# A change to a kernel

A Trainium2 kernel in raw Bass for eight cores. Each change is traced through the code before it is run; then its result is given, and at the end why.

## The inputs

From the reference program:

~~~python
kernel_name = 'mk_recurrent_d1_jaxref_1024_1e9bef'
~~~

The reference program's inputs, by name, type and shape, before any split over the cores:

~~~text
L0_attn_x: float32 [16, 2048, 1024]
L0_attn_Wq: float32 [1024, 1024]
L0_attn_Wk: float32 [1024, 1024]
L0_attn_Wv: float32 [1024, 2048]
L0_attn_Wg: float32 [1024, 2048]
L0_attn_Wo: float32 [2048, 1024]
L0_attn_gn_weight: float32 [512]
L0_ffn_w_gate: int32 [3072, 1024]
L0_ffn_w_up: int32 [3072, 1024]
L0_ffn_w_down: int32 [1024, 3072]
~~~

## The kernel

This version passes the check below.

~~~python
import numpy as np
import ml_dtypes
import concourse.bass as bass
import concourse.mybir as mybir
from concourse.bass_utils import run_bass_kernel_spmd
BF = ml_dtypes.bfloat16
F32 = mybir.dt.float32
BF16 = mybir.dt.bfloat16
I32 = mybir.dt.int32
AF = mybir.ActivationFunctionType
ALU = mybir.AluOpType
NCORE = 8
SEQ = 2
T = 2048
D = 1024
H = 4
DV = 512
KC = D // 128
HID = 3072
HM = HID // 128
NB = 4
NCH = 16
EPS = 1e-5
Q127 = 1.0 / 127.0
SQRT2 = 1.4142135623730951
MAGIC = float(0x5F3759DF)
GAMMAS = [1.0 - 2.0 ** (-5.0 - h) for h in range(H)]
GC = [g ** 128 for g in GAMMAS]
class Sem:
    def __init__(self, nc, name):
        self.h = nc.alloc_semaphore(name)
        self.n = 0
class Lane:
    def __init__(self):
        self.q = []
        self.seen = {}
    def wait(self, *toks):
        for tok in toks:
            if tok is None:
                continue
            sem, v = tok
            if v <= 0 or self.seen.get(sem, 0) >= v:
                continue
            self.seen[sem] = v
            self.q.append((None, sem, v))
    def do(self, fn, sem=None, k=1):
        self.q.append((fn, sem, k))
        if sem is None:
            return None
        sem.n += k
        return (sem, sem.n)
    def replay(self, eng):
        for fn, sem, k in self.q:
            if fn is None:
                eng.wait_ge(sem.h, k)
            else:
                ins = fn(eng)
                if sem is not None:
                    ins.then_inc(sem.h, k)
def _host_consts():
    f = np.arange(128, dtype=np.float64)
    inv_freq = 1.0 / (10000.0 ** (2.0 * f / 256.0))
    ang = np.outer(inv_freq, np.arange(T, dtype=np.float64))
    cosb = np.cos(ang).astype(BF)
    sinb = np.sin(ang).astype(BF)
    j = np.arange(128)
    idm = np.zeros((128, 256), dtype=np.float64)
    idm[:, 0:128] = np.eye(128)
    idm[:, 128:256] = (j[None, :] >= j[:, None])
    sml = np.zeros((128, 8), dtype=np.float64)
    for h in range(H):
        sml[:, h] = GAMMAS[h] ** (127.0 - j)
        c = GAMMAS[h] ** (j + 1.0) / 16.0
        sml[:, 4 + h] = 1024.0 * EPS / (c * c)
    return cosb, sinb, idm.astype(BF), sml.astype(np.float32)
def build_nc():
    nc = bass.Bass("TRN2", target_bir_lowering=False)
    DT = nc.dram_tensor
    x_d = DT("x", [SEQ * T, D], F32, kind="ExternalInput")
    wq_d = DT("wq", [H, 128, 2048], F32, kind="ExternalInput")
    wk_d = DT("wk", [H, 128, 2048], F32, kind="ExternalInput")
    wv_d = DT("wv", [H, 128, 4096], F32, kind="ExternalInput")
    wg_d = DT("wgt", [H, 128, 4096], F32, kind="ExternalInput")
    wo_d = DT("wo", [128, 16 * D], F32, kind="ExternalInput")
    gn_d = DT("gn", [128, 4], F32, kind="ExternalInput")
    fgw_d = DT("fgw", [HM, 128, D], I32, kind="ExternalInput")
    fuw_d = DT("fuw", [HM, 128, D], I32, kind="ExternalInput")
    fdw_d = DT("fdw", [128, HM * D], I32, kind="ExternalInput")
    cos_d = DT("cosb", [128, T], BF16, kind="ExternalInput")
    sin_d = DT("sinb", [128, T], BF16, kind="ExternalInput")
    idm_d = DT("idm", [128, 256], BF16, kind="ExternalInput")
    sml_d = DT("sml", [128, 8], F32, kind="ExternalInput")
    wgu_bf = DT("wgu_bf", [HM, 128, 2048], BF16, kind="Internal")
    og_sp = DT("og_sp", [SEQ * NCH, 128, 2048], BF16, kind="Internal")
    out_d = DT("out", [SEQ * T, D], F32, kind="ExternalOutput")
    base = (nc.sbuf_base + 31) // 32 * 32
    room = (nc.sbuf_usable_end - base) // 32 * 32
    nc.alloc_sbuf_tensor("arena", [128, room // 2], BF16)
    pos = [base]
    def at(name, cols, dt, offset):
        return nc.alloc_sbuf_tensor_at(name, [128, cols], dt, offset=offset)
    def take(nbytes):
        o = pos[0]
        pos[0] += (nbytes + 31) // 32 * 32
        assert pos[0] <= base + room, (pos[0], base + room)
        return o
    def new(name, cols, dt):
        return at(name, cols, dt, take(cols * (4 if dt == F32 else 2)))
    cos_sb = new("cos_sb", T, BF16)
    sin_sb = new("sin_sb", T, BF16)
    idm_sb = new("idm_sb", 256, BF16)
    sml_sb = new("sml_sb", 8, F32)
    gn_sb = new("gn_sb", 4, F32)
    ss_sb = new("ss_sb", 4, F32)
    st_sb = new("st_sb", 2 * 12, F32)
    mv_sb = new("mv_sb", 2 * 2, F32)
    nl_sb = new("nl_sb", 2 * 4, F32)
    nr_sb = new("nr_sb", 4 * 4, F32)
    xnT = new("xnT", KC * T, BF16)
    o_wo = take(32768)
    wo_sb = at("wo_sb", 16 * D, BF16, o_wo)
    xa = at("xa", 8 * D, F32, o_wo)
    r1 = take(24576)
    wgu = at("wgu", 6 * 2048, BF16, r1)
    r2 = take(49152)
    wd_sb = at("wd_sb", HM * D, BF16, r2)
    WB = []
    for nm, o in (("A", r1), ("B", r2), ("C", r2 + 24576)):
        WB.append((at("wq" + nm, 2048, BF16, o), at("wk" + nm, 2048, BF16, o + 4096),
                   at("wv" + nm, 4096, BF16, o + 8192), at("wg" + nm, 4096, BF16, o + 16384)))
    r3 = take(24576)
    hT = at("hT", HM * 512, BF16, r3)
    BL = []
    for i in range(2):
        o = r3 + 12288 * i
        BL.append((at(f"qT{i}", 1024, BF16, o), at(f"kT{i}", 1024, BF16, o + 2048),
                   at(f"vt{i}", 2048, BF16, o + 4096), at(f"gg{i}", 2048, BF16, o + 8192)))
    z1 = take(8192)
    ogl = at("ogl", 2 * 2048, BF16, z1)
    Sb = [at("S0", 1024, BF16, z1), at("S1", 1024, BF16, z1 + 2048)]
    eraw = at("eraw", 2 * 1024, BF16, z1 + 4096)
    z2 = take(8192)
    ropeA = at("ropeA", 1024, BF16, z2)
    ropeB = at("ropeB", 1024, BF16, z2 + 2048)
    og = at("og", 4 * 512, BF16, z2 + 4096)
    z3 = take(4096)
    ktok = at("ktok", 2 * 1024, BF16, z3)
    ox = [at("ox0", D, F32, z3), at("ox1", D, F32, z2), at("ox2", D, F32, z2 + 4096)]
    z4 = take(4096)
    g2 = at("g2", D, F32, z4)
    atm = at("atm", 2 * 128, BF16, z4)
    dump = at("dump", 512, BF16, z4 + 512)
    st0 = at("st0", 4 * 12, F32, z4 + 1536)
    mv0 = at("mv0", 4 * 2, F32, z4 + 1536 + 256)
    nl0 = at("nl0", 20, F32, z4 + 1536 + 320)
    sg = new("sg", 3 * 512, BF16)
    xl = new("xl", 2 * D, F32)
    xn = new("xn", 2 * D, BF16)
    ring = [nc.alloc_psum_tensor(f"R{i}", [128, 512], F32) for i in range(4)]
    OA = nc.alloc_psum_tensor("OA", [128, 1024], F32)
    U = nc.alloc_psum_tensor("U", [128, 1024], F32)
    S = {n: Sem(nc, n) for n in (
        "pe act dve poolc const gn wo0 wgH "
        "xl0 xl1 xa0 xa1 xa2 xa3 xa4 xa5 xa6 xa7 ox0 ox1 ox2 st0 st1 st2 "
        "ogs0 ogs1 ogs2 ogs3 kt0 kt1 xt0 xt1 xt2 xt3 ogl0 ogl1 cs0 cs1 cs2 cs3 "
        "wgu0 wgu1 wgu2 wgu3 wgu4 wgu5 wdb wdc pc0 pc1 pc2 pc3 "
        "wqA wkA wvA wgA wqB wkB wvB wgB wqC wkC wvC wgC").split()}
    PE, ACT, DVE, POOL, SP = Lane(), Lane(), Lane(), Lane(), Lane()
    sPE, sACT, sDVE, sPC = S["pe"], S["act"], S["dve"], S["poolc"]
    def dma(lane, sem, out, in_):
        return lane.do(lambda e: e.dma_start(out=out, in_=in_), sem, 16)
    def dma_t(sem, out, in_):
        return SP.do(lambda e: e.dma_start_transpose(out=out, in_=in_), sem, 16)
    ring_free = [None] * 4
    ring_i = [0]
    free = {"U": None, ("O", 0): None, ("O", 1): None}
    g2_free = [None]
    w_tok = {}
    w_use = [None] * 3
    w_half = [None]
    xn_tok = {}
    xl_tok, xl_free = [None] * 2, [None] * 2
    xn_free = [None] * 2
    blk_free = [dict(q=None, k=None, v=None, g=None) for _ in range(2)]
    rope_tok, v_tok, g_tok = {}, {}, {}
    rope_last = [None]
    ox_tok, ox_free = [None] * 3, [None] * 3
    kt_tok, kt_free = {}, [None] * 2
    eraw_free = [None] * 2
    t_const = [None]
    gn_tok = [None]
    def consts():
        for o_, i_ in ((idm_sb, idm_d), (sml_sb, sml_d)):
            t_const[0] = dma(SP, S["const"], o_[:, :], i_[:, :])
    def gn_load():
        gn_tok[0] = dma(SP, S["gn"], gn_sb[:, :], gn_d[:, :])
    cs_tok = [None] * NB
    def cs_load(n):
        for o_, i_ in ((cos_sb, cos_d), (sin_sb, sin_d)):
            cs_tok[n] = dma(SP, S[f"cs{n}"], o_[:, n * 512:(n + 1) * 512], i_[:, n * 512:(n + 1) * 512])
    def rsqrt16(lane, sem, tok, v, y, a, z):
        lane.wait(tok)
        t = lane.do(lambda e: e.tensor_scalar(out=y.bitcast(I32), in0=v.bitcast(I32), scalar1=-0.5,
                                              scalar2=MAGIC, op0=ALU.mult, op1=ALU.add), sem)
        for p, q, c in ((y, z, -3.0), (z, y, -12.0)):
            lane.wait(t)
            t = lane.do(lambda e, p=p: e.tensor_scalar(out=a, in0=p, scalar1=p, scalar2=v,
                                                       op0=ALU.mult, op1=ALU.mult), sem)
            lane.wait(t)
            t = lane.do(lambda e, p=p, q=q, c=c: e.tensor_scalar(out=q, in0=a, scalar1=c, scalar2=p,
                                                                 op0=ALU.add, op1=ALU.mult), sem)
        return t
    def ln_load(s, t):
        b = t % 2
        SP.wait(xl_free[b])
        row = s * T + t * 128
        xl_tok[b] = dma(SP, S[f"xl{b}"], xl[:, b * D:(b + 1) * D], x_d[row:row + 128, :])
    def ln_norm(s, t):
        b = t % 2
        xs = xl[:, b * D:(b + 1) * D]
        DVE.wait(xl_tok[b])
        DVE.do(lambda e: e.bn_stats(out=st_sb[:, b * 12:b * 12 + 6], in_=xs[:, 0:512]))
        t0 = DVE.do(lambda e: e.bn_stats(out=st_sb[:, b * 12 + 6:b * 12 + 12], in_=xs[:, 512:1024]), sDVE)
        DVE.wait(t0)
        t1 = DVE.do(lambda e: e.bn_aggr(out=mv_sb[:, b * 2:b * 2 + 2], in_=st_sb[:, b * 12:b * 12 + 12]), sDVE)
        DVE.wait(t1)
        v_ = nl_sb[:, b * 4:b * 4 + 1]
        t2 = DVE.do(lambda e: e.tensor_scalar(out=v_, in0=mv_sb[:, b * 2 + 1:b * 2 + 2],
                                              scalar1=256.0, scalar2=256.0 * EPS, op0=ALU.mult, op1=ALU.add), sDVE)
        t2 = rsqrt16(DVE, sDVE, t2, v_, nl_sb[:, b * 4 + 1:b * 4 + 2], nl_sb[:, b * 4 + 2:b * 4 + 3],
                     nl_sb[:, b * 4 + 3:b * 4 + 4])
        DVE.wait(t2, xn_free[b])
        t3 = DVE.do(lambda e: e.tensor_scalar(out=xn[:, b * D:(b + 1) * D], in0=xs,
                                              scalar1=mv_sb[:, b * 2:b * 2 + 1],
                                              scalar2=nl_sb[:, b * 4 + 1:b * 4 + 2],
                                              op0=ALU.subtract, op1=ALU.mult), sDVE)
        xl_free[b] = t3
        return t3
    xa_tok, xa_free = [None] * 8, [None] * 8
    def xa_load(t):
        q = t % 8
        SP.wait(xa_free[q])
        xa_tok[q] = dma(SP, S[f"xa{q}"], xa[:, q * D:(q + 1) * D], x_d[t * 128:(t + 1) * 128, :])
    st_last = [None] * 4
    def ln0_stats(t):
        c = t % 4
        xs = xa[:, (t % 8) * D:(t % 8 + 1) * D]
        DVE.wait(xa_tok[t % 8], st_last[c])
        DVE.do(lambda e: e.bn_stats(out=st0[:, c * 12:c * 12 + 6], in_=xs[:, 0:512]))
        t0 = DVE.do(lambda e: e.bn_stats(out=st0[:, c * 12 + 6:c * 12 + 12], in_=xs[:, 512:1024]), sDVE)
        DVE.wait(t0)
        st_last[c] = DVE.do(lambda e: e.bn_aggr(out=mv0[:, c * 2:c * 2 + 2],
                                                in_=st0[:, c * 12:c * 12 + 12]), sDVE)
    def ln0_chain(c0, m):
        v, y, z, a, nb = (nl0[:, o + c0:o + c0 + m] for o in (0, 4, 8, 12, 16))
        mv = mv0[:, 2 * c0:2 * (c0 + m)].rearrange("p (t w) -> p w t", w=2)
        DVE.wait(st_last[c0 + m - 1])
        t = DVE.do(lambda e: e.tensor_scalar(out=v, in0=mv[:, 1, :], scalar1=256.0, scalar2=256.0 * EPS,
                                             op0=ALU.mult, op1=ALU.add), sDVE)
        DVE.wait(t)
        t = DVE.do(lambda e: e.tensor_scalar(out=y.bitcast(I32), in0=v.bitcast(I32), scalar1=-0.5,
                                             scalar2=MAGIC, op0=ALU.mult, op1=ALU.add), sDVE)
        for p, q, k in ((y, z, -3.0), (z, y, -12.0)):
            DVE.wait(t)
            t = DVE.do(lambda e, p=p: e.tensor_mul(out=a, in0=p, in1=p), sDVE)
            DVE.wait(t)
            t = DVE.do(lambda e: e.tensor_mul(out=a, in0=a, in1=v), sDVE)
            DVE.wait(t)
            t = DVE.do(lambda e, p=p, q=q, k=k: e.scalar_tensor_tensor(out=q, in0=a, scalar=k, in1=p,
                                                                       op0=ALU.add, op1=ALU.mult), sDVE)
        DVE.wait(t)
        return DVE.do(lambda e: e.scalar_tensor_tensor(out=nb, in0=mv[:, 0, :], scalar=-1.0, in1=y,
                                                       op0=ALU.mult, op1=ALU.mult), sDVE)
    def ln0_apply(t, t_chain, act):
        c, b = t % 4, t % 2
        xs = xa[:, (t % 8) * D:(t % 8 + 1) * D]
        dst = xn[:, b * D:(b + 1) * D]
        if not act:
            DVE.wait(t_chain, xn_free[b])
            tok = DVE.do(lambda e: e.tensor_scalar(out=dst, in0=xs, scalar1=mv0[:, c * 2:c * 2 + 1],
                                                   scalar2=nl0[:, 4 + c:5 + c],
                                                   op0=ALU.subtract, op1=ALU.mult), sDVE)
        else:
            ACT.wait(t_chain, xn_free[b])
            tok = ACT.do(lambda e: e.activation(out=dst, in_=xs, func=AF.Identity, scale=nl0[:, 4 + c:5 + c],
                                                bias=nl0[:, 16 + c:17 + c]), sACT)
        xa_free[t % 8] = tok
        st_last[c] = tok
        return tok
    def ln_trans_pe(t, t_norm):
        b = t % 2
        r = ring_i[0] % 4
        ring_i[0] += 1
        X = ring[r][:, :].bitcast(BF16)
        PE.wait(t_const[0], t_norm, ring_free[r])
        def tr(e):
            for k in range(KC):
                ins = e.transpose(X[:, k * 128:(k + 1) * 128],
                                  xn[:, b * D + k * 128:b * D + (k + 1) * 128], idm_sb[:, 0:128])
            return ins
        t_pe = PE.do(tr, sPE)
        xn_free[b] = t_pe
        ACT.wait(t_pe)
        dst = xnT[:, :].rearrange("p (k t) -> p k t", k=KC)[:, :, t * 128:(t + 1) * 128]
        src = X.rearrange("p (k t) -> p k t", k=KC)
        ring_free[r] = ACT.do(lambda e: e.copy(out=dst, in_=src), sACT)
        xn_tok[(0, t)] = ring_free[r]
    def ln_trans(s, t, t_norm, t_room=None):
        b = t % 2
        SP.wait(t_norm, t_room)
        dst = xnT[:, :].rearrange("p (k t) -> p k t", k=KC)[:, :, t * 128:(t + 1) * 128]
        xn_tok[(s, t)] = xn_free[b] = dma_t(S[f"xt{t % 4}"], dst, xn[:, b * D:(b + 1) * D])
    def group(mm, *toks):
        r = ring_i[0] % 4
        ring_i[0] += 1
        PE.wait(ring_free[r], *toks)
        def go(e):
            for k in range(KC):
                l, m = mm(k)
                ins = e.matmul(ring[r][:, :], l, m, start=(k == 0), stop=(k == KC - 1))
            return ins
        return r, PE.do(go, sPE)
    def g_qk(s, bi, which, d):
        h, n = bi // 4, bi % 4
        wi = (0, 1, 2, 1)[h]
        w = WB[wi][which]
        r, tok = group(lambda k: (w[:, k * 256 + d * 128:k * 256 + (d + 1) * 128],
                                  xnT[:, k * T + n * 512:k * T + (n + 1) * 512]),
                       w_tok[(s, h, which)], *(xn_tok[(s, 4 * n + u)] for u in range(4)))
        e0 = which * 1024 + d * 512
        ACT.wait(tok, eraw_free[which])
        t_ev = ACT.do(lambda e: e.copy(out=eraw[:, e0:e0 + 512], in_=ring[r][:, :]), sACT)
        ring_free[r] = t_ev
        if d == 1:
            rope(s, bi, which, t_ev)
    def rope(s, bi, which, t_ev):
        n, sl = bi % 4, bi % 2
        er = eraw[:, which * 1024:(which + 1) * 1024].rearrange("p (d t) -> p d t", d=2)
        c_ = cos_sb[:, n * 512:(n + 1) * 512].unsqueeze(1).to_broadcast([128, 2, 512])
        s_ = sin_sb[:, n * 512:(n + 1) * 512].unsqueeze(1).to_broadcast([128, 2, 512])
        A3 = ropeA[:, :].rearrange("p (d t) -> p d t", d=2)
        B3 = ropeB[:, :].rearrange("p (d t) -> p d t", d=2)
        dst = BL[sl][which]
        DVE.wait(cs_tok[n], t_ev, rope_last[0])
        DVE.do(lambda e: e.tensor_mul(out=A3, in0=er, in1=c_))
        t1 = DVE.do(lambda e: e.tensor_mul(out=B3, in0=er, in1=s_), sDVE)
        eraw_free[which] = t1
        DVE.wait(t1, blk_free[sl]["q" if which == 0 else "k"])
        DVE.do(lambda e: e.tensor_sub(out=dst[:, 0:512], in0=ropeA[:, 0:512], in1=ropeB[:, 512:1024]))
        rope_tok[(s, bi, which)] = DVE.do(
            lambda e: e.tensor_add(out=dst[:, 512:1024], in0=ropeA[:, 512:1024], in1=ropeB[:, 0:512]), sDVE)
        rope_last[0] = rope_tok[(s, bi, which)]
        if which == 1:
            SP.wait(rope_last[0], kt_free[sl], ox_free[0])
            kt_tok[(s, bi)] = dma_t(S[f"kt{sl}"], ktok[:, sl * 1024:(sl + 1) * 1024].rearrange("p (c t) -> p c t", c=8),
                                    dst[:, :])
    def g_vg(s, bi, which, cc):
        h, n, sl = bi // 4, bi % 4, bi % 2
        wi = (0, 1, 2, 1)[h]
        w = WB[wi][which]
        t0 = n * 512 + cc * 128
        r, tok = group(lambda k: (xnT[:, k * T + t0:k * T + t0 + 128], w[:, k * 512:(k + 1) * 512]),
                       w_tok[(s, h, which)], w_half[0] if which == 3 else None, xn_tok[(s, 4 * n + cc)])
        dst = BL[sl][which][:, cc * 512:(cc + 1) * 512]
        if which == 2:
            ACT.wait(t_const[0], tok, blk_free[sl]["v"])
            t_ev = ACT.do(lambda e: e.activation(out=dst, in_=ring[r][:, :], func=AF.Identity,
                                                 scale=sml_sb[:, h:h + 1]), sACT)
            v_tok[(s, bi, cc)] = t_ev
        else:
            ACT.wait(tok, blk_free[sl]["g"])
            t_ev = ACT.do(lambda e: e.activation(out=dst, in_=ring[r][:, :], func=AF.Silu), sACT)
            g_tok[(s, bi, cc)] = t_ev
        ring_free[r] = t_ev
        if which == 3 and cc == 3:
            w_use[wi] = tok
    def proj(s, bi, g):
        if g < 4:
            g_qk(s, bi, g // 2, g % 2)
        else:
            g_vg(s, bi, 2 if g < 8 else 3, g % 4)
    class Ret:
        def __init__(self, s):
            self.s = s
            self.m, self.u, self.o, self.st, self.sq, self.og, self.r = ({} for _ in range(7))
            self.store = [None] * 4
            self.og_room = ox_free[2]
        def where(self, i):
            h, c = i // 16, i % 16
            bi = h * 4 + c // 4
            return h, c, bi, c % 4, bi % 2
        def scores(self, i):
            h, c, bi, cc, sl = self.where(i)
            qT, kT = BL[sl][0], BL[sl][1]
            r = ring_i[0] % 4
            ring_i[0] += 1
            PE.wait(rope_tok[(self.s, bi, 0)], rope_tok[(self.s, bi, 1)], ring_free[r])
            def sc(e):
                for d in range(2):
                    o = d * 512 + cc * 128
                    ins = e.matmul(ring[r][:, 0:128], kT[:, o:o + 128], qT[:, o:o + 128],
                                   start=(d == 0), stop=(d == 1))
                return ins
            t_at = PE.do(sc, sPE)
            DVE.wait(t_const[0], t_at, self.o.get(i - 2), g2_free[0])
            a = (i % 2) * 128
            self.m[i] = DVE.do(lambda e: e.scalar_tensor_tensor(
                out=atm[:, a:a + 128], in0=ring[r][:, 0:128], scalar=float(1.0 / GC[h]),
                in1=idm_sb[:, 128:256], op0=ALU.mult, op1=ALU.mult), sDVE)
            ring_free[r] = self.m[i]
        def upd(self, i):
            h, c, bi, cc, sl = self.where(i)
            if c == 15:
                return
            vt = BL[sl][2]
            b = sl * 1024 + cc * 128
            PE.wait(kt_tok[(self.s, bi)], v_tok[(self.s, bi, cc)], free["U"])
            def um(e):
                for d in range(2):
                    ins = e.matmul(U[:, d * 512:(d + 1) * 512], ktok[:, b + d * 512:b + d * 512 + 128],
                                   vt[:, cc * 512:(cc + 1) * 512], start=True, stop=True)
                return ins
            self.u[i] = PE.do(um, sPE)
            if cc == 3 or c == 14:
                kt_free[sl] = self.u[i]
            DVE.wait(self.u[i], self.o.get(i - 1))
            dst, src = Sb[(c + 1) % 2], Sb[c % 2]
            if c == 0:
                self.st[i + 1] = DVE.do(lambda e: e.tensor_copy(out=dst[:, :], in_=U[:, :]), sDVE)
            else:
                DVE.wait(self.st[i])
                self.st[i + 1] = DVE.do(lambda e: e.scalar_tensor_tensor(
                    out=dst[:, :], in0=src[:, :], scalar=float(GC[h]), in1=U[:, :],
                    op0=ALU.mult, op1=ALU.add), sDVE)
            free["U"] = self.st[i + 1]
        def out(self, i):
            h, c, bi, cc, sl = self.where(i)
            qT, vt = BL[sl][0], BL[sl][2]
            a = (i % 2) * 128
            ob = (i % 2) * 512
            PE.wait(self.m[i], v_tok[(self.s, bi, cc)], free["O", i % 2])
            if c > 0:
                PE.wait(self.st[i])
            def om(e):
                ins = e.matmul(OA[:, ob:ob + 512], atm[:, a:a + 128], vt[:, cc * 512:(cc + 1) * 512],
                               start=True, stop=(c == 0))
                if c > 0:
                    for d in range(2):
                        o = d * 512 + cc * 128
                        ins = e.matmul(OA[:, ob:ob + 512], qT[:, o:o + 128],
                                       Sb[c % 2][:, d * 512:(d + 1) * 512], start=False, stop=(d == 1))
                return ins
            self.o[i] = PE.do(om, sPE)
            ACT.wait(self.o[i], self.og.get(i - 4), self.sq.get(i - 1), g2_free[0])
            self.sq[i] = ACT.do(lambda e: e.activation(
                out=dump[:, :], in_=OA[:, ob:ob + 512], func=AF.Square, scale=SQRT2,
                accum_out=ss_sb[:, i % 4:i % 4 + 1]), sACT)
            q = i % 4
            POOL.wait(t_const[0], self.sq[i], self.og.get(i - 4))
            v_ = nr_sb[:, 4 * q:4 * q + 1]
            t = POOL.do(lambda e: e.tensor_scalar(
                out=v_, in0=ss_sb[:, q:q + 1], scalar1=sml_sb[:, 4 + h:5 + h], scalar2=None,
                op0=ALU.add), sPC)
            self.r[i] = rsqrt16(POOL, sPC, t, v_, nr_sb[:, 4 * q + 1:4 * q + 2],
                                nr_sb[:, 4 * q + 2:4 * q + 3], nr_sb[:, 4 * q + 3:4 * q + 4])
            if cc == 3:
                for w in "qkv":
                    blk_free[sl][w] = self.o[i]
            for f in paced.get((self.s, i), ()):
                f()
        def gate(self, i):
            h, c, bi, cc, sl = self.where(i)
            gg = BL[sl][3]
            q = i % 4
            DVE.wait(self.r[i], g_tok[(self.s, bi, cc)], self.store[i % 4], self.og_room)
            b, ob = (i % 4) * 512, (i % 2) * 512
            self.og[i] = DVE.do(lambda e: e.scalar_tensor_tensor(
                out=og[:, b:b + 512], in0=OA[:, ob:ob + 512], scalar=nr_sb[:, 4 * q + 1:4 * q + 2],
                in1=gg[:, cc * 512:(cc + 1) * 512], op0=ALU.mult, op1=ALU.mult), sDVE)
            free["O", i % 2] = self.og[i]
            if cc == 3:
                blk_free[sl]["g"] = self.og[i]
            SP.wait(self.og[i])
            self.store[i % 4] = dma(SP, S[f"ogs{i % 4}"], og_sp[self.s * NCH + c, :, h * 512:(h + 1) * 512],
                                    og[:, b:b + 512])
        def slot(self, j):
            i, part = j // 3, j % 3
            if part == 0:
                if 0 <= i < 64:
                    self.upd(i)
            elif part == 1:
                if 0 <= i + 1 < 64:
                    self.scores(i + 1)
                if 0 <= i - 1 < 64:
                    self.gate(i - 1)
            else:
                if 0 <= i < 64:
                    self.out(i)
    w_src = ((wq_d, "wq"), (wk_d, "wk"), (wv_d, "wv"), (wg_d, "wg"))
    def w_load(s, h, which, j):
        wi = (0, 1, 2, 1)[h]
        src, p = w_src[which]
        POOL.wait(w_use[wi])
        first = (s, h, which) == (0, 0, 3) and j < 2
        w_tok[(s, h, which)] = dma(POOL, S["wgH" if first else p + "ABC"[wi]], WB[wi][which][:, j * 1024:(j + 1) * 1024],
                                   src[h, :, j * 1024:(j + 1) * 1024])
    def w_pieces(s, h):
        return [(s, h, w, j) for w in ((2, 0, 1, 3) if (s, h) == (0, 0) else (0, 1, 2, 3)) for j in range(4 if w > 1 else 2)]
    pc_tok = [None] * 4
    def precast(m, up):
        q = m // 6
        pc_tok[q] = dma(POOL, S[f"pc{q}"], wgu_bf[m, :, up * 1024:(up + 1) * 1024], (fgw_d, fuw_d)[up][m, :, :])
    wo_tok = [None]
    def wo_load(k):
        POOL.wait(*xa_free)
        wo_tok[0] = dma(POOL, S["wo0"], wo_sb[:, k * D:(k + 1) * D], wo_d[:, k * D:(k + 1) * D])
    def wo_scale():
        POOL.wait(wo_tok[0], gn_tok[0])
        for k in range(16):
            wo_tok[0] = POOL.do(lambda e, k=k: e.tensor_scalar(
                out=wo_sb[:, k * D:(k + 1) * D], in0=wo_sb[:, k * D:(k + 1) * D],
                scalar1=gn_sb[:, k % 4:k % 4 + 1], scalar2=2.0, op0=ALU.mult, op1=ALU.mult), sPC)
    def wd_load(m):
        up = m // 12
        POOL.wait(w_use[1 + up])
        wd_tok[up] = dma(POOL, S["wdc" if up else "wdb"], wd_sb[:, m * D:(m + 1) * D], fdw_d[:, m * D:(m + 1) * D])
    paced = {}
    def pace(s, first, last, fns):
        for n, f in enumerate(fns):
            paced.setdefault((s, first + n * (last - first + 1) // len(fns)), []).append(f)
    for s_ in range(SEQ):
        for h_, first, last in ((1, 0, 7), (2, 16, 23), (3, 30, 37)):
            pace(s_, first, last, [lambda a=a: w_load(*a) for a in w_pieces(s_, h_)])
        pace(s_, 46, 61, [lambda m=m: wd_load(m) for m in range(12, 24)])
    pieces = [lambda m=m, up=up: precast(m, up) for m in range(HM) for up in range(2)]
    pace(0, 8, 15, pieces[0:16])
    pace(0, 24, 29, pieces[16:28])
    pace(0, 30, 37, pieces[28:32])
    pace(0, 38, 45, [lambda k=k: wo_load(k) for k in range(16)])
    pace(0, 46, 61, pieces[32:48])
    wgu_tok = [None] * 6
    wgu_free = [None] * 6
    wd_tok = {}
    h_tok = {}
    sg_free = [None] * 3
    f_last = [None]
    n_wgu = [0]
    def wgu_load(m):
        q = n_wgu[0] % 6
        n_wgu[0] += 1
        SP.wait(wgu_free[q], pc_tok[m // 6])
        wgu_tok[q] = dma(SP, S[f"wgu{q}"], wgu[:, q * 2048:(q + 1) * 2048], wgu_bf[m, :, :])
    def gate_up(s, b, m, up):
        q = m % 6
        w0 = q * 2048 + up * 1024
        r, tok = group(lambda k: (wgu[:, w0 + k * 128:w0 + (k + 1) * 128],
                                  xnT[:, k * T + b * 512:k * T + (b + 1) * 512]),
                       wgu_tok[q])
        g0 = (m % 3) * 512
        if not up:
            ACT.wait(tok, sg_free[m % 3])
            t_ev = ACT.do(lambda e: e.activation(out=sg[:, g0:g0 + 512], in_=ring[r][:, :],
                                                 func=AF.Silu, scale=Q127), sACT)
            ring_free[r] = t_ev
            h_tok["g", m] = t_ev
        else:
            wgu_free[q] = tok
            DVE.wait(tok, h_tok["g", m], f_last[0])
            if b == 0:
                DVE.wait(*(blk_free[m // 12][w] for w in "qkvg"))
            t_ev = DVE.do(lambda e: e.tensor_mul(out=hT[:, m * 512:(m + 1) * 512], in0=sg[:, g0:g0 + 512],
                                                 in1=ring[r][:, :]), sDVE)
            ring_free[r] = t_ev
            sg_free[m % 3] = t_ev
            h_tok[m] = t_ev
        return tok
    ogl_tok, ogl_free = [None] * 2, [None] * 2
    def ogl_load(s, t, ret):
        q = t % 2
        SP.wait(ogl_free[q], *ret.store)
        ogl_tok[q] = dma_t(S[f"ogl{q}"], ogl[:, q * 2048:(q + 1) * 2048].rearrange("p (c t) -> p c t", c=16),
                           og_sp[s * NCH + t, :, :])
    def ox_load(s, t):
        q = t % 3
        row = s * T + t * 128
        SP.wait(ox_free[q])
        ox_tok[q] = dma(SP, S[f"ox{q}"], ox[q][:, :], x_d[row:row + 128, :])
    def tile_out(s, b, tt):
        t = b * 4 + tt
        PE.wait(free["U"], wd_tok[0], wd_tok[1])
        n_last = [None]
        def fm(e, k):
            for n in range(2):
                ins = e.matmul(U[:, n * 512:(n + 1) * 512],
                               hT[:, k * 512 + tt * 128:k * 512 + (tt + 1) * 128],
                               wd_sb[:, k * D + n * 512:k * D + (n + 1) * 512],
                               start=(k == 0), stop=(k == HM - 1))
            return ins
        for k in range(HM):
            PE.wait(h_tok[k])
            n_last[0] = PE.do(lambda e, k=k: fm(e, k), sPE if k == HM - 1 else None)
        t_f = n_last[0]
        f_last[0] = t_f
        ACT.wait(t_f, g2_free[0])
        t_g = ACT.do(lambda e: e.activation(out=g2[:, :], in_=U[:, :], func=AF.Silu,
                                            scale=Q127 * Q127), sACT)
        free["U"] = t_g
        PE.wait(ogl_tok[t % 2], wo_tok[0], free["O", 0], free["O", 1])
        def sm(e):
            for k in range(16):
                for n in range(2):
                    ins = e.matmul(OA[:, n * 512:(n + 1) * 512],
                                   ogl[:, (t % 2) * 2048 + k * 128:(t % 2) * 2048 + (k + 1) * 128],
                                   wo_sb[:, k * D + n * 512:k * D + (n + 1) * 512],
                                   start=(k == 0), stop=(k == 15))
            return ins
        t_s = PE.do(sm, sPE)
        ogl_free[t % 2] = t_s
        DVE.wait(t_s, t_g)
        t_m = DVE.do(lambda e: e.tensor_mul(out=g2[:, :], in0=g2[:, :], in1=OA[:, :]), sDVE)
        free["O", 0] = free["O", 1] = t_m
        DVE.wait(t_m, ox_tok[t % 3])
        t_a = DVE.do(lambda e: e.tensor_add(out=ox[t % 3][:, :], in0=ox[t % 3][:, :], in1=g2[:, :]), sDVE)
        g2_free[0] = t_a
        SP.wait(t_a)
        row = s * T + t * 128
        ox_free[t % 3] = dma(SP, S[f"st{t % 3}"], out_d[row:row + 128, :], ox[t % 3][:, :])
        return t_f, t_s
    def warm(n):
        PE.wait(t_const[0])
        for _ in range(n):
            PE.do(lambda e: e.matmul(ring[3][:, 0:256], idm_sb[:, 0:128], idm_sb[:, :], start=True, stop=True))
    def order(s, bi):
        if s == 0 and bi < 2:
            return (4, 5, 6, 7, 0, 1, 2, 3, 8, 9, 10, 11)
        if s == 0 and bi < 4:
            return (4, 5, 0, 1, 2, 3, 6, 7, 8, 9, 10, 11)
        return range(12)
    ln_tok = {}
    def ln0_pair(t):
        ln0_stats(t)
        ln0_stats(t + 1)
        t_c = ln0_chain(t % 4, 2)
        for u in range(2):
            ln_tok[t + u] = ln0_apply(t + u, t_c, u == 1)
    xa_load(0)
    xa_load(1)
    consts()
    xa_load(2)
    xa_load(3)
    cs_load(0)
    POOL.wait(xa_tok[0])
    for a_ in w_pieces(0, 0):
        w_load(*a_)
        if a_[2:] == (3, 1):
            w_half[0] = w_tok[(0, 0, 3)]
    ACT.wait(t_const[0])
    ACT.do(lambda e: e.activation(out=dump[:, 0:128], in_=idm_sb[:, 0:128], func=AF.Silu))
    warm(32)
    ln0_pair(0)
    ln_trans_pe(0, ln_tok[0])
    ln_trans_pe(1, ln_tok[1])
    warm(16)
    ln0_pair(2)
    SP.wait(w_half[0])
    for t in range(4, 8):
        xa_load(t)
    cs_load(1)
    for t in range(8, 12):
        xa_load(t)
    gn_load()
    def ln0_step(bi, n):
        t = 4 * (bi + 1)
        if bi == 0:
            if n in (1, 2):
                ln_trans_pe(n + 1, ln_tok[n + 1])
            elif n > 9:
                u = t + 2 * (n - 10)
                ln0_pair(u)
                ln_trans(0, u, ln_tok[u])
                ln_trans(0, u + 1, ln_tok[u + 1])
        elif n == 0:
            cs_load(bi + 1)
        elif n < 5:
            ln0_stats(t + n - 1)
        elif n == 6:
            ln_tok["c"] = ln0_chain(0, 4)
        elif n in (7, 9):
            for u in (t + n - 7, t + n - 6):
                ln_trans(0, u, ln0_apply(u, ln_tok["c"], True))
                if u + 4 < NCH:
                    xa_load(u + 4)
    for s in range(SEQ):
        ret = Ret(s)
        for bi in range(16):
            for n, g in enumerate(order(s, bi)):
                ret.slot((bi - 1) * 12 + n)
                proj(s, bi, g)
                if s == 0 and bi < 3:
                    ln0_step(bi, n)
            if bi >= 10:
                if bi == 10:
                    for q in range(6):
                        wgu_free[q] = w_use[0]
                    n_wgu[0] = 0
                wgu_load(bi - 10)
        for b in range(NB):
            for m in range(HM):
                for up in range(2):
                    if b == 0:
                        ret.slot(180 + 2 * m + up)
                    gu_last = gate_up(s, b, m, up)
                if m + 6 < HM:
                    wgu_load(m + 6)
                if b == 0 and 1 <= m < 13:
                    POOL.wait(h_tok["g", m])
                    wd_load(m - 1)
                if s == 0 and b == 0 and m == 13:
                    wo_scale()
                if m == 18:
                    if b == 0:
                        ogl_free[0] = ogl_free[1] = ret.o[63]
                        SP.wait(rope_tok[(s, 15, 0)], rope_tok[(s, 15, 1)], *ret.store)
                    ogl_load(s, 4 * b, ret)
                    ogl_load(s, 4 * b + 1, ret)
                    ox_load(s, 4 * b)
                    if s + 1 < SEQ:
                        if b == 0:
                            ln_load(s + 1, 0)
                            ln_load(s + 1, 1)
            if b < NB - 1:
                for m in range(6):
                    wgu_load(m)
            elif s + 1 < SEQ:
                w_use[0] = wgu_free[5]
                for a_ in w_pieces(s + 1, 0):
                    w_load(*a_)
            for tt in range(4):
                t = 4 * b + tt
                if tt < 3:
                    ox_load(s, t + 1)
                t_f, t_s = tile_out(s, b, tt)
                if tt < 2:
                    ogl_load(s, t + 2, ret)
                if s + 1 < SEQ:
                    ln_trans(s + 1, t, ln_norm(s + 1, t), gu_last)
                    if t + 2 < NCH:
                        ln_load(s + 1, t + 2)
        if s + 1 < SEQ:
            for i in range(2):
                blk_free[i] = dict(q=f_last[0], k=f_last[0], v=f_last[0], g=f_last[0])
            eraw_free[0] = eraw_free[1] = t_s
            w_use[1] = w_use[2] = f_last[0]
            DVE.wait(ox_free[1])
    SP.wait(*ox_free)
    with nc.Block() as blk:
        @blk.sync
        def _(e):
            SP.replay(e)
        @blk.tensor
        def _(e):
            PE.replay(e)
        @blk.scalar
        def _(e):
            ACT.replay(e)
        @blk.vector
        def _(e):
            DVE.replay(e)
        @blk.gpsimd
        def _(e):
            POOL.replay(e)
    return nc
_NC_CACHE = None
def kernel(L0_attn_x, L0_attn_Wq, L0_attn_Wk, L0_attn_Wv, L0_attn_Wg,
           L0_attn_Wo, L0_attn_gn_weight, L0_ffn_w_gate, L0_ffn_w_up,
           L0_ffn_w_down):
    global _NC_CACHE
    f32 = lambda a: np.asarray(a, dtype=np.float32)
    i32 = lambda a: np.asarray(a, dtype=np.int32)
    C = np.ascontiguousarray
    x = f32(L0_attn_x)
    def heads(w, n):
        return C(f32(w).reshape(KC, 128, H, n).transpose(2, 1, 0, 3).reshape(H, 128, KC * n))
    wq, wk = heads(L0_attn_Wq, 256), heads(L0_attn_Wk, 256)
    wv, wg = heads(L0_attn_Wv, 512), heads(L0_attn_Wg, 512)
    wo = C(f32(L0_attn_Wo).reshape(16, 128, D).transpose(1, 0, 2).reshape(128, 16 * D))
    gn = C(f32(L0_attn_gn_weight).reshape(4, 128).T)
    def ffn(w):
        return C(i32(w).reshape(HM, 128, KC, 128).transpose(0, 3, 2, 1).reshape(HM, 128, D))
    fgw, fuw = ffn(L0_ffn_w_gate), ffn(L0_ffn_w_up)
    fdw = C(i32(L0_ffn_w_down).T.reshape(HM, 128, D).transpose(1, 0, 2).reshape(128, HM * D))
    cosb, sinb, idm, sml = _host_consts()
    if _NC_CACHE is None:
        _NC_CACHE = build_nc()
    nc = _NC_CACHE
    in_maps = []
    for c in range(NCORE):
        in_maps.append({
            "x": C(x[c * SEQ:(c + 1) * SEQ].reshape(SEQ * T, D)),
            "wq": wq, "wk": wk, "wv": wv, "wgt": wg, "wo": wo, "gn": gn,
            "fgw": fgw, "fuw": fuw, "fdw": fdw,
            "cosb": cosb, "sinb": sinb, "idm": idm, "sml": sml,
        })
    res = run_bass_kernel_spmd(nc, in_maps, core_ids=list(range(NCORE)))
    outs = [r["out"].reshape(SEQ, T, D) for r in res.results]
    return np.concatenate(outs, axis=0)
~~~

## The check

Each version is built for the chip and then run in the instruction-level simulator with its race detector on. The run must end, and the outputs must be finite and agree with the reference within bounds. A version can fail by a data race, a semaphore race, a deadlock, NaN or inf, wrong values, a read of memory that it has not written, or a refusal by the build. The simulator fills memory that was never written with NaN and refuses most reads of bytes that still belong to an earlier tile.

## Change 1, to the kernel above

~~~diff
--- before.py
+++ after.py
@@ -606,25 +606,33 @@
                                             scale=Q127 * Q127), sACT)
         free["U"] = t_g
         PE.wait(ogl_tok[t % 2], wo_tok[0], free["O", 0], free["O", 1])
-        def sm(e):
-            for k in range(16):
-                for n in range(2):
-                    ins = e.matmul(OA[:, n * 512:(n + 1) * 512],
-                                   ogl[:, (t % 2) * 2048 + k * 128:(t % 2) * 2048 + (k + 1) * 128],
-                                   wo_sb[:, k * D + n * 512:k * D + (n + 1) * 512],
-                                   start=(k == 0), stop=(k == 15))
-            return ins
-        t_s = PE.do(sm, sPE)
-        ogl_free[t % 2] = t_s
-        DVE.wait(t_s, t_g)
-        t_m = DVE.do(lambda e: e.tensor_mul(out=g2[:, :], in0=g2[:, :], in1=OA[:, :]), sDVE)
-        free["O", 0] = free["O", 1] = t_m
-        DVE.wait(t_m, ox_tok[t % 3])
-        t_a = DVE.do(lambda e: e.tensor_add(out=ox[t % 3][:, :], in0=ox[t % 3][:, :], in1=g2[:, :]), sDVE)
-        g2_free[0] = t_a
-        SP.wait(t_a)
-        row = s * T + t * 128
-        ox_free[t % 3] = dma(SP, S[f"st{t % 3}"], out_d[row:row + 128, :], ox[t % 3][:, :])
+        pieces = [(0, 1024, OA[:, :])]
+        if s == SEQ - 1 and t == NCH - 1:
+            PE.wait(*ring_free)
+            pieces = [(0, 512, OA[:, 0:512]), (512, 256, OA[:, 512:768]), (768, 256, ring[0][:, 0:256])]
+        for c0, w, bank in pieces:
+            c1 = c0 + w
+            def sm(e, c0=c0, w=w, bank=bank):
+                for k in range(16):
+                    for c in range(0, w, 512):
+                        n = min(512, w - c)
+                        ins = e.matmul(bank[:, c:c + n],
+                                       ogl[:, (t % 2) * 2048 + k * 128:(t % 2) * 2048 + (k + 1) * 128],
+                                       wo_sb[:, k * D + c0 + c:k * D + c0 + c + n], start=(k == 0), stop=(k == 15))
+                return ins
+            t_s = PE.do(sm, sPE)
+            ogl_free[t % 2] = t_s
+            DVE.wait(t_s, t_g)
+            t_m = DVE.do(lambda e, c0=c0, c1=c1, bank=bank: e.tensor_mul(out=g2[:, c0:c1], in0=g2[:, c0:c1],
+                                                                         in1=bank), sDVE)
+            free["O", 0] = free["O", 1] = t_m
+            DVE.wait(t_m, ox_tok[t % 3])
+            t_a = DVE.do(lambda e, c0=c0, c1=c1: e.tensor_add(out=ox[t % 3][:, c0:c1], in0=ox[t % 3][:, c0:c1],
+                                                              in1=g2[:, c0:c1]), sDVE)
+            g2_free[0] = t_a
+            SP.wait(t_a)
+            row = s * T + t * 128
+            ox_free[t % 3] = dma(SP, S[f"st{t % 3}"], out_d[row:row + 128, c0:c1], ox[t % 3][:, c0:c1])
         return t_f, t_s
     def warm(n):
         PE.wait(t_const[0])
~~~

### Trace

**Step 1. The diff, in order.** There is one hunk, inside `tile_out`, after the wait `PE.wait(ogl_tok[t % 2], wo_tok[0], free["O", 0], free["O", 1])`.
- a) New local list `pieces`. The default is one entry `(0, 1024, OA[:, :])`; for `s == SEQ - 1 and t == NCH - 1` (s=1, t=15) there are three entries, the last on `ring[0][:, 0:256]`, plus `PE.wait(*ring_free)`.
- b) `sm` gets defaults `c0, w, bank` and an inner column loop of steps of 512.
- c) The multiply into `g2`, the add into `ox[t % 3]` and their tokens move into the loop, with columns `c0:c1`.
- d) The store is per piece, on `S["st0"]` for t=15.

**Step 2. The default path, s=0, t=0 and s=1, t=7.** `pieces` has one entry with c0=0, w=1024, c1=1024. In `sm`, `range(0, 1024, 512)` gives c=0 and 512, and n is 512 both times. The outputs are `OA[:, 0:512]` and `OA[:, 512:1024]`, one bank each. The moving operand is `wo_sb[:, k*1024 + 0 + c : +512]`. This is the old instruction list in the old order, with start at k=0 and stop at k=15. The multiply reads `g2[:, 0:1024]` and `OA[:, :]`, and the add and the store cover 0:1024. The tokens are counted as before, so these 31 tiles are unchanged.

**Step 3. Names and late binding.** Is any name captured too late, given that `replay` runs the functions after all the recording? `sm` binds `c0, w, bank` by default arguments; its `k, c, n` are its own locals. The multiply binds `c0, c1, bank`, the add binds `c0, c1`. `t` is local to one call of `tile_out` and never reassigned in it. `dma` receives the slices as arguments, so each call has its own closure.

The outer `pieces` list of precast functions is a variable of `build_nc`. The assignment in `tile_out` makes a separate local, and the outer list has been consumed by `pace` already. `bank` is an access pattern that is sliced again as `bank[:, c:c + n]`; the code slices such a value elsewhere, as in `xs[:, 0:512]` and `X[:, k * 128:...]`. Nothing breaks when the code is built in Python.

**Step 4. Columns at s=1, t=15.**
- Piece 0: c0=0, w=512, c=0, n=512. Output is `OA[:, 0:512]`, moving operand `k*1024 + 0 .. 512`.
- Piece 1: c0=512, w=256, n=256. Output is `OA[:, 512:768]`, moving operand `k*1024 + 512 .. 768`.
- Piece 2: c0=768, w=256, n=256. Output is `ring[0][:, 0:256]`, moving operand `k*1024 + 768 .. 1024`.

At k=15 the last moving column is 15·1024+1024 = 16384, the width of `wo_sb`. The three ranges cover 0..1024 once. The multiply pairs `g2[:, 768:1024]` with `ring[0][:, 0:256]`, both 256 wide, and the output columns are 768:1024. The values stay those of the full product.

**Step 5. Accumulation groups.** Does one group's start clear another's bits? The Trainium skill's PSUM page states that a first matmul clears the written bits over its whole 2 KiB bank. Piece 0 lies in OA's first bank, piece 1 in its second, piece 2 in the bank of `ring[0]`. Each bank holds one open group, opened at k=0 and run to k=15 with nothing else in that bank. Columns 768:1024 of OA keep old data, and no instruction reads them afterwards. No sum is lost.

**Step 6. Who used `ring[0]` last?** Before t=15 the ring was last written by `gate_up` for s=1, b=3. Each such group sets `ring_free[r] = t_ev`, an ACT token for the gate half and a DVE token for the up half. 48 groups per b fill all four entries. `PE.wait(*ring_free)` comes before all three pieces, so the reader of ring[0] has finished. Nothing after s=1, t=15 uses the ring again, so the missing update of `ring_free[0]` harms nobody.

Could that wait hang? Its tokens come from evacuations recorded before any `tile_out` of b=3. The down projection in this very call already waited on `h_tok[k]`, which follow those evacuations. There is no cycle.

**Step 7. Bank conflicts while the pieces overlap.** After piece 0, PE goes on to piece 1 while DVE reads `OA[:, 0:512]`. That is a write in OA's second bank against a read in its first. Then PE writes ring[0]'s bank while DVE reads OA's second bank. Each multiply waits its own `t_s`, so a bank is read only after its own group has completed. ACT's read of `U` is in other banks. PE's first write in OA waits `free["O", 0]` and `free["O", 1]`, the multiply of t=14. No pair shares a bank at one time.

**Step 8. `g2` and `ox[0]`.** `DVE.wait(t_s, t_g)` in piece 0 covers ACT's write of all 1024 columns; later pieces skip that token, as already seen on the same queue. Within a piece the add waits `t_m`, so its read of `g2[:, c0:c1]` follows the write. Across pieces the columns are disjoint: while the store of piece 0 reads `ox[0][:, 0:512]`, DVE writes 512:768 and then 768:1024. `ox_tok[0]` was waited before the first add, and the load it stands for filled the whole row. `g2_free[0]` is read by no later user.

**Step 9. Semaphore `st0` with three stores.** The suspicion: three DMAs in flight on one semaphore, and the DMA page warns that an intermediate count does not tell which one landed. The previous store on `st0` is that of t=12; `ox_load(s, 15)` does `SP.wait(ox_free[0])` on it before loading, so it is complete. The three new stores raise the target by 16 each, and `ox_free[0]` holds only the last, the total. The sole wait after them is `SP.wait(*ox_free)` at the end, and the total needs all 48 increments. No partial value is ever waited on.

The DRAM destinations are the same rows with disjoint columns 0:512, 512:768, 768:1024, so their completion order is free.

**Step 10. Operand rules.** The matmul outputs are fp32 of at most 512 columns, each within one bank. Each multiply has one PSUM input, `bank`, and one SBUF input, `g2`. All start at partition 0 and at offsets that are multiples of 4 bytes. The stores move runs of 1 or 2 KiB per partition. No new memory is allocated. The returned `t_s` is the last piece's, and at s=1 the main loop uses it nowhere.

**Step 11. Weighing.** No fault was met. The riskiest new access is the PE write into `ring[0][:, 0:256]`, closed by `PE.wait(*ring_free)`; next is the shared `st0`, closed by the final wait on the total. The forecast is that this version passes.

Verdict before the run: it passes the check (chance of passing: 95 in 100).

### Result

The version passed the check. It also gave the right result on a Trainium2 chip.

## Why change 1 passed

A near version failed with a data race:

~~~text
PsumBankConflict: PSUM bank conflict (core 0): DVE READ(OA) and the earlier PE WRITE(OA) both use PSUM bank 5, partitions 0-31, and nothing orders them: the earlier instruction is PE instruction #9664 and engine DVE is only synchronized with PE instructions through #9648.
Prior Instruction I-12275 :  PE Matmult out=[dt.float32@OA_set+768:[[1024, 128], [1, 256]]] in=[dt.bfloat16@wo_sb_54_set+16128:[[16384, 128], [1, 256]], dt.bfloat16@ogl_79_set+3968:[[4096, 128], [1, 128]]] start_tensor_calc=False stop_tensor_calc=True tile_size=(128, 128) tile_position=(0, 0)  update:S[pe]++1
[cut]
~~~

From that version to this one:

~~~diff
--- before.py
+++ after.py
@@ -607,20 +607,23 @@
         free["U"] = t_g
         PE.wait(ogl_tok[t % 2], wo_tok[0], free["O", 0], free["O", 1])
-        last = s == SEQ - 1 and t == NCH - 1
-        for banks in (((0, 512),), ((512, 256),), ((768, 256),)) if last else (((0, 512), (512, 512)),):
-            c0 = banks[0][0]
-            c1 = sum(banks[-1])
-            def sm(e, banks=banks):
+        pieces = [(0, 1024, OA[:, :])]
+        if s == SEQ - 1 and t == NCH - 1:
+            PE.wait(*ring_free)
+            pieces = [(0, 512, OA[:, 0:512]), (512, 256, OA[:, 512:768]), (768, 256, ring[0][:, 0:256])]
+        for c0, w, bank in pieces:
+            c1 = c0 + w
+            def sm(e, c0=c0, w=w, bank=bank):
                 for k in range(16):
-                    for c, w in banks:
-                        ins = e.matmul(OA[:, c:c + w],
+                    for c in range(0, w, 512):
+                        n = min(512, w - c)
+                        ins = e.matmul(bank[:, c:c + n],
                                        ogl[:, (t % 2) * 2048 + k * 128:(t % 2) * 2048 + (k + 1) * 128],
-                                       wo_sb[:, k * D + c:k * D + c + w], start=(k == 0), stop=(k == 15))
+                                       wo_sb[:, k * D + c0 + c:k * D + c0 + c + n], start=(k == 0), stop=(k == 15))
                 return ins
             t_s = PE.do(sm, sPE)
             ogl_free[t % 2] = t_s
             DVE.wait(t_s, t_g)
-            t_m = DVE.do(lambda e, c0=c0, c1=c1: e.tensor_mul(out=g2[:, c0:c1], in0=g2[:, c0:c1],
-                                                              in1=OA[:, c0:c1]), sDVE)
+            t_m = DVE.do(lambda e, c0=c0, c1=c1, bank=bank: e.tensor_mul(out=g2[:, c0:c1], in0=g2[:, c0:c1],
+                                                                         in1=bank), sDVE)
             free["O", 0] = free["O", 1] = t_m
             DVE.wait(t_m, ox_tok[t % 3])
~~~

The place most likely to break is the final tile, where PE starts the next piece while DVE still evacuates the one before. Columns 512 to 768 and 768 to 1024 of `OA` lie in the same 2 KiB bank, because `OA` holds 1024 fp32 columns and a bank holds 512. The near version wrote both ranges into `OA`.

Its message shows a DVE read of `OA` synchronized with PE only through #9648, against PE #9664, which writes `OA_set+768`. The gap is 16 instructions, the 16 matmuls of the third piece, so the reader is likely the second piece's multiply. The operands agree: 15·1024+768 = 16128 and 2048+15·128 = 3968.

This version puts the third piece in `ring[0][:, 0:256]`, and its multiply reads the same `bank`. `PE.wait(*ring_free)` orders that write after the ring's last evacuations.

The deciding rule is stated by the message and by the Trainium skill's PSUM page: a bank within a 32-partition quadrant, not a column range, is the unit two engines must not touch unordered. In the kernel before the change, one multiply followed all of `sm`, and `free["O", 0]` and `free["O", 1]` held back the next tile. The near version on a chip: not run.

The trace in hindsight. The forecast was right. Step 7 decided it: it paired each PE write with the DVE read running beside it and placed them in different banks, the hazard on which the near version failed. Step 6 closed the other half, the earlier use of `ring[0]`. Recounted: 31 unchanged tiles, 48 groups per block, column 16384, 48 increments on `st0`, and t=12 as the previous store there all hold. The result settles the doubts over `ring[0]` and over three stores sharing one semaphore, in the simulator; the chip run gave the right result as well. No step rested on left-out lines.

To carry over. When a PSUM evacuation is split so that matmuls of the next piece overlap it, map every piece to its 2 KiB bank. Disjoint columns of one bank, in the same 32-partition quadrant, still conflict when two engines touch them unordered, and a write into a borrowed bank must be ordered after its last reader.
